# Four-head graph attention over a dense adjacency, then residual layer norm

A Trainium2 kernel in raw Bass, and a series of changes to it. Each change is traced through the code, then its result is given.

The kernel projects x for all four heads at once, then walks four chunks of 1024 output rows as 128 groups, each pairing one head with four 128-node source tiles. The sync engine streams adjacency rows in; the vector engine converts them to fp8, the tensor engine turns them, and the scalar and vector engines store them in `edges`. For each group the scalar engine, joined in most groups by the vector engine, writes the score comparison to `above`, and the vector engine forms `imat` and, for most groups, `jmat`. The tensor engine multiplies these into PSUM by weights split into three bf16 parts, and the vector engine joins the sums and finishes normalisation with help from Pool. Counting semaphores such as `i_ready`, `j_ready`, `group_summed` and `start_read_dve` order the engines, and `link` orders dependent instructions within one engine.

## The reference

~~~python
import numpy as np
import jax
import jax.numpy as jnp
def _softmax(x, axis=-1):
    return jax.nn.softmax(x, axis=axis)
def _gelu(x):
    return jax.nn.gelu(x, approximate=True)
def _silu(x):
    return jax.nn.silu(x)
def _sigmoid(x):
    return jax.nn.sigmoid(x)
def _layernorm(x, axis=-1, eps=1e-05):
    m = jnp.mean(x, axis=axis, keepdims=True)
    v = jnp.var(x, axis=axis, keepdims=True)
    return (x - m) / jnp.sqrt(v + eps)
def _scatter_add(tgt, idx, src, axis=0):
    return tgt.at[idx].add(src)
def _segment_sum(src, seg, n):
    return jax.ops.segment_sum(src, seg, n)
kernel_name = 'mk_adj_resnorm_d1_adj_r2_04494c'
def setup_inputs(seed: int=0):
    np.random.seed(seed)
    _w = jnp.asarray
    def _rec_inputs():
        import jax
        import jax.numpy as jnp
        _gk = jax.random.key(seed)
        x = -0.001003 + 1 * jax.random.normal(jax.random.fold_in(_gk, 1), (4096, 128), jnp.float32)
        _a = jax.random.bernoulli(jax.random.fold_in(_gk, 2), 0.00390625, (4096, 4096))
        adj = _a.astype(jnp.int32)
        return (x, adj)
    x, adj = _rec_inputs()
    def _L0_gnn_setup():
        import jax, jax.numpy as jnp
        import numpy as np
        IN_FEATURES = 128
        OUT_FEATURES = 128
        N_HEADS = 4
        N_HIDDEN = OUT_FEATURES // N_HEADS
        N_NODES = 3072
        SLOPE = 0.01
        MASK_VAL = -9000000000000000.0
        key = jax.random.key(seed)
        k1, k2, k3, k4 = jax.random.split(key, 4)
        h = jax.random.normal(k1, (N_NODES, IN_FEATURES), dtype=jnp.float32)
        adj_mat = jax.random.randint(k2, (N_NODES, N_NODES), 0, 2, dtype=jnp.int32)
        W = jax.random.normal(k3, (IN_FEATURES, N_HIDDEN * N_HEADS), dtype=jnp.float32) * (1.414 * np.sqrt(2.0 / (IN_FEATURES + N_HIDDEN * N_HEADS)))
        a = jax.random.normal(k4, (N_HEADS, 2 * N_HIDDEN, 1), dtype=jnp.float32) * (1.414 * np.sqrt(2.0 / (2 * N_HIDDEN + 1)))
        return {'h': h, 'adj_mat': adj_mat, 'W': W, 'a': a}
    _L0_gnn_all = _L0_gnn_setup()
    _L0_gnn_in = {k: v for k, v in _L0_gnn_all.items() if k in ('W', 'a')}
    del _L0_gnn_all
    return {'x': x, 'adj': adj, 'L0_gnn_W': _L0_gnn_in['W'], 'L0_gnn_a': _L0_gnn_in['a']}
def reference(x, adj, L0_gnn_W, L0_gnn_a):
    import jax
    import jax.numpy as jnp
    def _L0_gnn_ref(h, adj_mat, W, a):
        import jax, jax.numpy as jnp
        import numpy as np
        IN_FEATURES = 128
        OUT_FEATURES = 128
        N_HEADS = 4
        N_HIDDEN = OUT_FEATURES // N_HEADS
        N_NODES = 3072
        SLOPE = 0.01
        MASK_VAL = -9000000000000000.0
        n_nodes = h.shape[0]
        ht = (h @ W).reshape(n_nodes, N_HEADS, N_HIDDEN).transpose(1, 0, 2)
        src = jnp.einsum('hnd,hd->hn', ht, a[:, :N_HIDDEN, 0])
        tgt = jnp.einsum('hnd,hd->hn', ht, a[:, N_HIDDEN:, 0])
        e = src[:, :, None] + tgt[:, None, :]
        e = jnp.where(e >= 0, e, SLOPE * e)
        e = jnp.where(adj_mat[None, :, :] > 0, e, MASK_VAL)
        attn = jax.nn.softmax(e, axis=-1)
        h_prime = jnp.einsum('hnm,hmd->hnd', attn, ht)
        return h_prime.transpose(1, 0, 2).reshape(n_nodes, OUT_FEATURES)
    x = _layernorm(x + _L0_gnn_ref(x, adj, L0_gnn_W, L0_gnn_a), axis=-1)
    return x
_drawn_inputs = setup_inputs
def setup_inputs(seed=0):
    import zlib
    import numpy as np
    out = dict(_drawn_inputs(seed))
    spreads = {}
    factors = {}
    for name, (base, spread) in spreads.items():
        noise = np.random.default_rng([zlib.crc32(name.encode()), seed]).standard_normal(out[name].shape)
        drawn = base * np.exp(spread * noise) if base else spread * noise
        out[name] = jnp.asarray(drawn.astype(out[name].dtype))
    for name, factor in factors.items():
        out[name] = (out[name] * factor).astype(out[name].dtype)
    return out
~~~

## The kernel

This version passes the check below.

~~~python
import concourse.bass as bass
from concourse import mybir
from contextlib import ExitStack
def graph_attention_residual_norm(
    nc: bass.Bass,
    x: bass.AP,
    adj: bass.AP,
    W: bass.AP,
    a: bass.AP,
    score_rows: bass.AP,
    out: bass.AP,
):
    fp32 = mybir.dt.float32
    bf16 = mybir.dt.bfloat16
    fp8 = mybir.dt.float8e4
    i32 = mybir.dt.int32
    u32 = mybir.dt.uint32
    u8 = mybir.dt.uint8
    ALU = mybir.AluOpType
    ACT = mybir.ActivationFunctionType
    AX = mybir.AxisListType
    N, F = x.shape
    H = a.shape[0]
    D = F // H
    K = D + 1
    PARTS = 3
    KP = PARTS * K
    P = 128
    R = 2
    B = N // (P * R)
    T = B * R
    GT = 4
    GB = GT // R
    G = T // GT
    CH = 1024
    NCH = N // CH
    NT = CH // P
    HB = B // 2
    HALF = N // 2
    STEPS = 2 * NT
    GROUPS = H * G
    ALLG = NCH * GROUPS
    ACC = 6
    PER = 2
    BANK = 512
    NB_ACC = NT // PER
    READS = NB_ACC // 2
    DVE_TILES = ((1, 1, 1, 1, 0), (1, 0), (1, 0), (1,))
    BY_MATMUL = ((0, 0, 1), (0, 0, 1), (0, 0, 1), (0, 0, 0, 0, 1))
    ACT_STORES = tuple(range(0, STEPS, 2))
    CONVERT_FROM, CONVERT_SPAN = 0, GROUPS - 6
    TURN_LAG = 0
    CONVERT_FROM_0, CONVERT_SPAN_0 = 10, GROUPS - 11
    DVE_STORE_LAG, ACT_STORE_LAG = 4, 6
    JOIN_AT = 2
    FINISH_AT = (4, 6)
    X_AT = 10
    SROW_AFTER = 6
    FIRST_CONVERT = (-1, 0, 1, 1, 2, 2, 3, 3)
    FIRST_TURN = (0, 0, 1, 1, 2, 2, 3, 3)
    FIRST_STORE = (0, 1, 2, 2, 3, 3, 4, 4)
    FIRST_BY_ACT = 4
    SPLIT_AT = (None, 1, 4, 7)
    SPLIT_DVE_LAG, SPLIT_ACT_LAGS = 2, (3, 5, 6)
    BIG = float(2 ** 60)
    TINY = float(2.0 ** -100)
    EPS = 1e-5
    CSLOTS, ISLOTS, JSLOTS = 4, 3, 3
    EDGE, I_SHIFT = -0.125, 5
    XSUMS = N // BANK
    HALF_STEPS = NT
    PROJ_CONVERT = {2: 1, 8: 2, 13: 3}
    PROJ_TURN = {4: 0, 9: 1, 14: 2}
    PROJ_STORE = {7: 0, 12: 1}
    EARLY = HALF_STEPS
    convert_at, turn_at, store_at = {}, {}, {}
    for k in range(EARLY, STEPS):
        i = k - EARLY
        convert_at.setdefault(FIRST_CONVERT[i], []).append(k)
        turn_at.setdefault(FIRST_TURN[i], []).append(k)
        store_at.setdefault(FIRST_STORE[i], []).append(k)
    for k in range(STEPS, NCH * STEPS):
        c, i = k // STEPS, k % STEPS
        start, span = (CONVERT_FROM_0, CONVERT_SPAN_0) if c == 1 else (CONVERT_FROM, CONVERT_SPAN)
        at = (c - 1) * GROUPS + start + i * span // (STEPS - 1)
        convert_at.setdefault(at, []).append(k)
        turn_at.setdefault(at + TURN_LAG, []).append(k)
        needed = c * GROUPS + (0 if i < HALF_STEPS else G // 2)
        by = (at + ACT_STORE_LAG, needed + 1) if i in ACT_STORES else (at + DVE_STORE_LAG, needed - 1)
        store_at.setdefault(min(by), []).append(k)
    def dve_tiles(g):
        tiles = DVE_TILES[g // GROUPS]
        return tiles[g % len(tiles)]
    def j_by_matmul(g):
        which = BY_MATMUL[g // GROUPS]
        return bool(which[g % len(which)])
    def act_stores(k):
        return k < FIRST_BY_ACT or k >= STEPS and k % STEPS in ACT_STORES
    def stores_before(k, by_act):
        return sum(act_stores(i) == by_act for i in range(k))
    act_before = [0]
    dve_before = [0]
    j_groups = [g for g in range(ALLG) if not j_by_matmul(g)]
    j_before = [0]
    for g in range(ALLG):
        act_before.append(act_before[-1] + GT - dve_tiles(g))
        dve_before.append(dve_before[-1] + dve_tiles(g))
        j_before.append(j_before[-1] + (not j_by_matmul(g)))
    def bank_of(s, j):
        return ((s % H) * NB_ACC + j) % ACC
    def reads_before(s, j):
        had = [(s0, j0) for s0 in range(s) for j0 in range(NB_ACC) if bank_of(s0, j0) == bank_of(s, j)]
        return had[-1][0] * READS + had[-1][1] // 2 + 1 if had else None
    ctx = ExitStack()
    with ctx:
        def sb(name, shape, dt):
            return ctx.enter_context(nc.sbuf_tensor(name, shape, dt))
        def pb(name, shape, dt):
            return ctx.enter_context(nc.psum_tensor(name, shape, dt))
        def sem(name):
            return ctx.enter_context(nc.semaphore(name))
        adj_rows = sb("adj_rows", [P, 2, HALF], i32)
        edge_rows = sb("edge_rows", [P, 2, HALF], fp8)
        edges = sb("edges", [P, 2, G, GB * CH * R], u8)
        above = sb("above", [P, CSLOTS, GB * CH * R], u8)
        ij = sb("ij", [P, ISLOTS + JSLOTS, GB * CH * R], u8)
        imat, jmat = ij[:, 0:ISLOTS, :], ij[:, ISLOTS:, :]
        weights = sb("weights", [P, T + 1, H, 2 * KP], bf16)
        srow = sb("srow", [P, 2, CH], fp32)
        heads = sb("heads", [P, NT, H, K], fp32)
        joined = sb("joined", [P, NT, 2, K], fp32)
        y = sb("y", [P, NT, F], fp32)
        rden = sb("rden", [P, NT, H], fp32)
        stats = sb("stats", [P, NT, 6], fp32)
        moments = sb("moments", [P, NT, 2], fp32)
        rstd = sb("rstd", [P, NT], fp32)
        power = sb("power", [P, NT], fp32)
        ident = sb("ident", [P, P], fp32)
        ident16 = sb("ident16", [P, P], bf16)
        ones = sb("ones", [P, P], bf16)
        onesf = sb("onesf", [H, P], fp32)
        wraw = sb("wraw", [P, F], fp32)
        avec = sb("avec", [P, H, 2, D], fp32)
        wprod = sb("wprod", [P, H, 2, D], fp32)
        wa = sb("wa", [P, 2, H], fp32)
        wx = sb("wx", [P, H * K + H], fp32)
        xsum = sb("xsum", [P, XSUMS], fp32)
        t = sb("t", [P, T, H], fp32)
        tneg = sb("tneg", [P, T, H], fp32)
        tbig = sb("tbig", [P, T, H], fp32)
        eA = sb("eA", [P, T, H], fp32)
        eB = sb("eB", [P, T, H], fp32)
        ab = sb("ab", [P, T, H, 2], fp32)
        tmax = sb("tmax", [P, H], fp32)
        tcol = sb("tcol", [H, 1], fp32)
        tdiag = sb("tdiag", [H, H], fp32)
        tall = sb("tall", [P, H], fp32)
        meanw = sb("meanw", [P, H, K], fp32)
        split = sb("split", [P, T * K], fp32)
        s_all = sb("s_all", [P, H, T], fp32)
        s_turned = sb("s_turned", [H * T, P], fp32)
        early = edges[:, 1, :, :].rearrange("p g c -> p (g c)").bitcast(fp32)
        WIDE = H * K + H
        features = early[:, 0:T * WIDE].rearrange("p (t c) -> p t c", t=T)
        h1 = features[:, :, 0:H * K].rearrange("p t (h k) -> p t h k", h=H)
        unsplit = [early[:, T * WIDE + i * T * K:T * WIDE + (i + 1) * T * K] for i in range(3)] + [split[:, :]]
        xq = above[:, :, :].rearrange("p s c -> p (s c)").bitcast(fp32)[:, 0:T * F].rearrange(
            "p (b r f) -> p b r f", b=B, r=R)
        xT = ij[:, :, :].rearrange("p s c -> p (s c)").bitcast(fp32)[:, 0:T * F]
        def split_a(h):
            return unsplit[h % 2].rearrange("p (t k) -> p t k", k=K)
        def split_b(h):
            return unsplit[2 + h % 2].rearrange("p (t k) -> p t k", k=K)
        def part_of(h, side, part):
            return weights[:, 0:T, h, side * KP + part * K:side * KP + (part + 1) * K]
        acc_all = pb("acc_all", [P, ACC, PER, BANK // PER], fp32)
        acc = acc_all[:, :, :, 0:2 * KP]
        tr = [pb(f"tr{i}", [P, 2 * BANK], bf16) for i in range(2)]
        def columns(i, j):
            first = (i // R) * CH * R + i % R
            if j is None:
                return slice(first, first + CH * R - R + 1, R)
            return slice(first + j * P * R, first + (j + 1) * P * R - R + 1, R)
        def start_bank(u):
            return acc_all[:, u % ACC, :, :].rearrange("p j c -> p (j c)")
        U_XT = 0
        U_PROJ = U_XT + N // BANK
        U_S = U_PROJ + T // 2
        U_TMAX = U_S + 1
        U_TALL = U_TMAX + 1
        U_MEAN = U_TALL + 1
        U_ALL = U_MEAN + 1
        VECTOR_READS = tuple(range(U_PROJ + 1, U_S, 2)) + (U_TMAX, U_TALL, U_MEAN)
        x_in = [sem(f"x_in{i}") for i in range(2)]
        w_in, a_in, y_in = sem("w_in"), sem("a_in"), sem("y_in")
        adj_in = [sem(f"adj_in{i}") for i in range(2)]
        srow_in = [sem(f"srow_in{i}") for i in range(2)]
        s_out, y_out = sem("s_out"), sem("y_out")
        ident_ready, consts_ready = sem("ident_ready"), sem("consts_ready")
        pool_chain = sem("pool_chain")
        dve_chain = sem("dve_chain")
        wx_ready = sem("wx_ready")
        start_filled = sem("start_filled")
        start_read_act = sem("start_read_act")
        start_read_dve = sem("start_read_dve")
        s_ready = sem("s_ready")
        tmax_ready, tdiag_ready = sem("tmax_ready"), sem("tdiag_ready")
        t_ready = sem("t_ready")
        exp_in, exp_done = sem("exp_in"), sem("exp_done")
        a_residual1, a_residual2 = sem("a_residual1"), sem("a_residual2")
        b_product = sem("b_product")
        b_residual1, b_residual2 = sem("b_residual1"), sem("b_residual2")
        b_high = sem("b_high")
        a_middle, b_middle = sem("a_middle"), sem("b_middle")
        a_split, b_split = sem("a_split"), sem("b_split")
        mean_split = sem("mean_split")
        rows_converted = sem("rows_converted")
        words_turned = sem("words_turned")
        stored_act, stored_dve = sem("stored_act"), sem("stored_dve")
        act_above, dve_above = sem("act_above"), sem("dve_above")
        i_ready, j_ready = sem("i_ready"), sem("j_ready")
        group_summed = sem("group_summed")
        sums_read = sem("sums_read")
        rden_ready, added = sem("rden_ready"), sem("added")
        moments_ready, rstd_ready, y_normed = sem("moments_ready"), sem("rstd_ready"), sem("y_normed")
        def store_place(k):
            c, n, half = k // STEPS, k % NT, k // NT % 2
            blocks = edges[:, c % 2, :, :].rearrange("p g (b x) -> p (g b) x", b=GB)
            return blocks[:, half * HB:(half + 1) * HB, n * P * R:(n + 1) * P * R]
        def start_was_read(eng, u):
            by_dve = sum(v <= u for v in VECTOR_READS)
            if u in VECTOR_READS:
                eng.wait_ge(start_read_dve, by_dve)
            else:
                eng.wait_ge(start_read_act, u + 1 - by_dve)
        def heads_are_split(eng):
            eng.wait_ge(exp_in, 2)
            eng.wait_ge(a_split, H)
            eng.wait_ge(b_split, H)
        def was_stored(eng, k):
            eng.wait_ge(stored_act if act_stores(k) else stored_dve, stores_before(k + 1, act_stores(k)))
        block = ctx.enter_context(nc.Block())
        x_tiles = x.rearrange("(b q r) f -> q b (r f)", q=P, r=R)
        x_rows = x.rearrange("(c b q r) f -> c q b r f", c=NCH, q=P, r=R)
        out_rows = out.rearrange("(c b q r) f -> c q b r f", c=NCH, q=P, r=R)
        y_rows = y[:, :, :].rearrange("p (b r) f -> p b r f", r=R)
        adj_tiles = adj.rearrange("(b q r) m -> b r q m", q=P, r=R)
        @block.sync
        def _(sp):
            for i in range(2):
                sp.dma_start(xq[:, i * HB:(i + 1) * HB, :, :].rearrange("p b r f -> p b (r f)"),
                             x_tiles[:, i * HB:(i + 1) * HB, :]).then_inc(x_in[i], 16)
            sp.dma_start(wraw[:, :], W).then_inc(w_in, 16)
            sp.dma_start(avec[:, :, :, :].rearrange("p h k d -> p (h k d)"),
                         a.rearrange("h e o -> (h e o)").partition_broadcast(P)).then_inc(a_in, 16)
            def load_adj(k):
                if k >= 2:
                    sp.wait_ge(rows_converted, k - 1)
                n, half = k // STEPS * NT + k % NT, k // NT % 2
                sp.dma_start(adj_rows[:, k % 2, :],
                             adj_tiles[n // R, n % R, :, half * HALF:(half + 1) * HALF]).then_inc(adj_in[k % 2], 16)
            def load_srow(s):
                c, h = s // H, s % H
                if s >= 2:
                    sp.wait_ge(act_above, act_before[(s - 1) * G])
                    sp.wait_ge(dve_above, dve_before[(s - 1) * G])
                sp.dma_start(srow[:, s % 2, :],
                             score_rows[h, c * CH:(c + 1) * CH].partition_broadcast(P)).then_inc(srow_in[s % 2], 16)
            for k in range(SROW_AFTER):
                load_adj(k)
            sp.wait_ge(s_out, 16)
            load_srow(0)
            load_srow(1)
            for k in range(SROW_AFTER, EARLY + len(convert_at[-1]) + 2):
                load_adj(k)
            sp.dma_start(y_rows, x_rows[0]).then_inc(y_in, 16)
            for g in range(ALLG):
                c, gc, s = g // GROUPS, g % GROUPS, g // G
                if g % G == 0 and s >= 1 and s + 1 < NCH * H:
                    load_srow(s + 1)
                for k in convert_at.get(g, ()):
                    if k + 2 < NCH * STEPS:
                        load_adj(k + 2)
                if gc == X_AT and c:
                    sp.wait_ge(y_normed, c)
                    sp.dma_start(out_rows[c - 1], y_rows).then_inc(y_out, 16)
                    sp.wait_ge(y_out, 16 * c)
                    sp.dma_start(y_rows, x_rows[c]).then_inc(y_in, 16)
            sp.wait_ge(y_normed, NCH)
            sp.dma_start(out_rows[NCH - 1], y_rows).then_inc(y_out, 16)
            sp.wait_ge(y_out, 16 * NCH)
        @block.gpsimd
        def _(pool):
            made = [0]
            def link(ins):
                made[0] += 1
                ins.then_inc(pool_chain, 1)
                pool.wait_ge(pool_chain, made[0])
            link(pool.memset(ident[:, :], 0.0))
            pool.affine_select(out=ident[:, :], in_=ident[:, :], compare_op=ALU.not_equal, fill=1.0,
                               base=0, pattern=[[-1, P]], channel_multiplier=1).then_inc(ident_ready, 1)
            pool.wait_ge(ident_ready, 1)
            link(pool.tensor_copy(ident16[:, :], ident[:, :]))
            link(pool.memset(ones[:, :], 1.0))
            link(pool.memset(power[:, :], -0.5))
            link(pool.memset(meanw[:, :, :], 0.0))
            pool.memset(onesf[:, :], 1.0).then_inc(consts_ready, 1)
            pool.wait_ge(exp_done, 2)
            link(pool.tensor_scalar(eB[:, :, :], eB[:, :, :], -1.0, 0.0, ALU.mult, ALU.add))
            for h in range(H):
                if h >= 2:
                    pool.wait_ge(b_split, h - 1)
                pool.tensor_tensor(split_b(h), h1[:, :, h, :],
                                   eB[:, :, h:h + 1].broadcast_to([P, T, K]), ALU.mult).then_inc(b_product, 1)
                for part in range(2):
                    pool.wait_ge((b_high, b_middle)[part], h + 1)
                    pool.tensor_tensor(split_b(h), split_b(h), part_of(h, 1, part),
                                       ALU.subtract).then_inc((b_residual1, b_residual2)[part], 1)
            for c in range(NCH):
                pool.wait_ge(moments_ready, c + 1)
                link(pool.tensor_scalar(rstd[:, :], moments[:, :, 1], 1.0, EPS, ALU.mult, ALU.add))
                pool.tensor_tensor(rstd[:, :], rstd[:, :], power[:, :], ALU.pow).then_inc(rstd_ready, 1)
        @block.scalar
        def _(act):
            def store_edges(k):
                act.wait_ge(words_turned, k + 1)
                c = k // STEPS
                if c == 1:
                    heads_are_split(act)
                if c >= 2:
                    act.wait_ge(group_summed, (c - 1) * GROUPS)
                act.copy(store_place(k).bitcast(fp32), tr[k % 2][:, :].bitcast(fp32).rearrange("p (b n) -> p b n", b=HB)
                         ).then_inc(stored_act, 1)
            for k in range(N // BANK):
                act.wait_ge(start_filled, U_XT + k + 1)
                nc.scalar.activation(xT[:, k * BANK:(k + 1) * BANK], start_bank(U_XT + k), ACT.Identity,
                                     accum_out=xsum[:, k:k + 1]).then_inc(start_read_act, 1)
            for p in range(T // 2):
                if p % 2 == 0:
                    act.wait_ge(start_filled, U_PROJ + p + 1)
                    act.copy(features[:, 2 * p:2 * p + 2, :].rearrange("p t c -> p (t c)"),
                             start_bank(U_PROJ + p)[:, 0:2 * WIDE]).then_inc(start_read_act, 1)
                if p in PROJ_STORE:
                    store_edges(PROJ_STORE[p])
            act.wait_ge(start_filled, U_S + 1)
            act.copy(s_turned[:, :], start_bank(U_S)[:, 0:P]).then_inc(start_read_act, 1)
            start_was_read(act, U_S)
            act.dma_start(score_rows.rearrange("h (t q) -> (h t) q", q=P), s_turned[:, :]).then_inc(s_out, 16)
            for k in range(len(PROJ_STORE), 4):
                store_edges(k)
            act.wait_ge(exp_in, 1)
            nc.scalar.activation(eA[:, :, :], eA[:, :, :], ACT.Exp).then_inc(exp_done, 1)
            nc.scalar.activation(eB[:, :, :], eB[:, :, :], ACT.Exp, scale=0.01).then_inc(exp_done, 1)
            act.wait_ge(exp_in, 2)
            nc.scalar.activation(ab[:, :, :, :], ab[:, :, :, :], ACT.Exp).then_inc(exp_done, 1)
            def round_a(h, part):
                act.wait_ge((a_residual1, a_residual2)[part - 1], h + 1)
                act.copy(part_of(h, 0, part), split_a(h)).then_inc((a_middle, a_split)[part - 1], 1)
            def round_b(h, part):
                act.wait_ge((b_product, b_residual1, b_residual2)[part], h + 1)
                act.copy(part_of(h, 1, part), split_b(h)).then_inc((b_high, b_middle, b_split)[part], 1)
            def compare(g, tiles):
                h, b, s = g // G % H, g % G, g // G
                for i in tiles:
                    nc.scalar.activation(above[:, g % CSLOTS, columns(i, None)], srow[:, s % 2, :], ACT.Sigmoid,
                                         bias=tbig[:, b * GT + i, h:h + 1], scale=BIG).then_inc(act_above, 1)
            round_b(0, 0)
            round_a(0, 1)
            act.wait_ge(t_ready, 1)
            act.wait_ge(srow_in[0], 16)
            mine = [(g, i) for g in range(2) for i in range(GT - dve_tiles(g))]
            rounds = [(round_b, 1), (round_a, 2), (round_b, 2)]
            for at, (g, i) in enumerate(mine):
                compare(g, (i,))
                if at < len(rounds):
                    rounds[at][0](0, rounds[at][1])
            for g in range(ALLG):
                s = g // G
                if g >= 2:
                    if g % G == 0:
                        act.wait_ge(srow_in[s % 2], 16 * (s // 2 + 1))
                    if g >= CSLOTS:
                        act.wait_ge(i_ready, g - CSLOTS + 1)
                    compare(g, range(GT - dve_tiles(g)))
                for k in store_at.get(g, ()):
                    if act_stores(k):
                        store_edges(k)
                for hs in range(1, H):
                    for part in range(PARTS):
                        if g == SPLIT_AT[hs] + SPLIT_ACT_LAGS[part]:
                            round_b(hs, part)
                            if part < PARTS - 1:
                                round_a(hs, part + 1)
        @block.vector
        def _(dve):
            made = [0]
            def link(ins):
                made[0] += 1
                ins.then_inc(dve_chain, 1)
                dve.wait_ge(dve_chain, made[0])
            def convert(k):
                dve.wait_ge(adj_in[k % 2], 16 * (k // 2 + 1))
                if k >= 2:
                    dve.wait_ge(words_turned, k - 1)
                nc.vector.tensor_scalar(edge_rows[:, k % 2, :], adj_rows[:, k % 2, :], 0.0, EDGE,
                                        ALU.is_gt, ALU.mult, saturate=False).then_inc(rows_converted, 1)
            def store_edges(k):
                dve.wait_ge(words_turned, k + 1)
                c = k // STEPS
                if c == 1:
                    heads_are_split(dve)
                if c >= 2:
                    dve.wait_ge(group_summed, (c - 1) * GROUPS)
                nc.vector.tensor_copy(store_place(k).bitcast(u32), tr[k % 2][:, :].bitcast(u32).rearrange("p (b n) -> p b n", b=HB)
                                      ).then_inc(stored_dve, 1)
            dve.wait_ge(w_in, 16)
            dve.wait_ge(a_in, 16)
            w3 = wraw[:, :].rearrange("p (h d) -> p h d", h=H)
            link(nc.vector.tensor_tensor(wprod[:, :, :, :], w3.unsqueeze(2).broadcast_to([P, H, 2, D]),
                                         avec[:, :, :, :], ALU.mult))
            link(nc.vector.tensor_reduce(wa[:, :, :].rearrange("p k h -> p h k"), wprod[:, :, :, :], AX.X, ALU.add))
            by_head = wx[:, 0:H * K].rearrange("p (h k) -> p h k", h=H)
            nc.vector.tensor_copy(by_head[:, :, 0:D], w3)
            nc.vector.tensor_copy(by_head[:, :, D], wa[:, 1, :])
            nc.vector.tensor_copy(wx[:, H * K:], wa[:, 0, :]).then_inc(wx_ready, 1)
            convert(0)
            for p in range(T // 2):
                if p % 2:
                    dve.wait_ge(start_filled, U_PROJ + p + 1)
                    nc.vector.tensor_copy(features[:, 2 * p:2 * p + 2, :].rearrange("p t c -> p (t c)"),
                                          start_bank(U_PROJ + p)[:, 0:2 * WIDE]).then_inc(start_read_dve, 1)
                if p in PROJ_CONVERT:
                    convert(PROJ_CONVERT[p])
            start_was_read(dve, U_S - 2)
            start_was_read(dve, U_S - 1)
            nc.vector.tensor_copy(s_all[:, :, :].rearrange("p h t -> p t h"),
                                  features[:, :, H * K:]).then_inc(s_ready, 1)
            link(nc.vector.tensor_copy(t[:, :, :], h1[:, :, :, D]))
            nc.vector.tensor_reduce(tmax[:, :], t[:, :, :].rearrange("p t h -> p h t"), AX.X,
                                    ALU.max).then_inc(tmax_ready, 1)
            nc.vector.memset(h1[:, :, :, D], 1.0)
            dve.wait_ge(start_filled, U_TMAX + 1)
            link(nc.vector.tensor_reduce(tcol[:, :], start_bank(U_TMAX)[0:H, 0:P], AX.X, ALU.max))
            nc.vector.tensor_scalar(tdiag[:, :], ident[0:H, 0:H], tcol[:, :], None,
                                    ALU.mult).then_inc(tdiag_ready, 1)
            dve.sem_inc(start_read_dve, 1)
            dve.wait_ge(start_filled, U_TALL + 1)
            nc.vector.tensor_copy(tall[:, :], start_bank(U_TALL)[:, 0:H]).then_inc(start_read_dve, 1)
            start_was_read(dve, U_TALL)
            for to in (eA, eB):
                last = nc.vector.tensor_tensor(to[:, :, :], t[:, :, :],
                                               tall[:, :].unsqueeze(1).broadcast_to([P, T, H]), ALU.subtract)
            last.then_inc(exp_in, 1)
            nc.vector.tensor_scalar(tneg[:, :, :], t[:, :, :], -1.0, None, ALU.mult)
            nc.vector.tensor_scalar(tbig[:, :, :], t[:, :, :], BIG, None, ALU.mult).then_inc(t_ready, 1)
            dve.wait_ge(start_filled, U_S + 1)
            s_th = s_all[:, :, :].rearrange("p h t -> p t h")
            link(nc.vector.tensor_tensor(s_th, s_th, tall[:, :].unsqueeze(1).broadcast_to([P, T, H]),
                                         ALU.add))
            nc.vector.tensor_scalar(ab[:, :, :, 0], s_th, 0.99, 0.0, ALU.mult, ALU.min)
            nc.vector.tensor_scalar(ab[:, :, :, 1], s_th, -0.99, 0.0, ALU.mult,
                                    ALU.min).then_inc(exp_in, 1)
            def compare(g):
                h, b, s = g // G % H, g % G, g // G
                n = dve_tiles(g)
                if n and b < 2:
                    dve.wait_ge(srow_in[s % 2], 16 * (s // 2 + 1))
                if n and g >= CSLOTS:
                    dve.wait_ge(i_ready, g - CSLOTS + 1)
                for i in range(GT - n, GT):
                    nc.vector.tensor_scalar(above[:, g % CSLOTS, columns(i, None)], srow[:, s % 2, :],
                                            tneg[:, b * GT + i, h:h + 1], None, ALU.is_ge).then_inc(dve_above, 1)
            def split_head(h, part):
                if part == 0:
                    if h >= 2:
                        dve.wait_ge(a_split, h - 1)
                    link(nc.vector.tensor_tensor(split_a(h), h1[:, :, h, :],
                                                 eA[:, :, h:h + 1].broadcast_to([P, T, K]), ALU.mult))
                    link(nc.vector.tensor_copy(part_of(h, 0, 0), split_a(h)))
                else:
                    dve.wait_ge(a_middle, h + 1)
                nc.vector.tensor_tensor(split_a(h), split_a(h), part_of(h, 0, part),
                                        ALU.subtract).then_inc((a_residual1, a_residual2)[part], 1)
            convert(4)
            dve.wait_ge(exp_done, 1)
            split_head(0, 0)
            split_head(0, 1)
            convert(5)
            store_edges(4)
            dve.wait_ge(consts_ready, 1)
            dve.wait_ge(start_filled, U_MEAN + 1)
            link(nc.vector.tensor_scalar(meanw[0:XSUMS, :, :].rearrange("p h k -> p (h k)"),
                                         start_bank(U_MEAN)[0:XSUMS, 0:H * K], TINY, None,
                                         ALU.mult))
            dve.sem_inc(start_read_dve, 1)
            link(nc.vector.memset(meanw[0:XSUMS, :, D], TINY * (N // XSUMS)))
            both = weights[:, T, :, :].rearrange("p h (z c k) -> p h z c k", z=2, k=K)
            for part in range(PARTS):
                link(nc.vector.tensor_copy(both[:, :, :, part, :], meanw[:, :, :].unsqueeze(2).broadcast_to([P, H, 2, K])))
                if part < PARTS - 1:
                    link(nc.vector.tensor_tensor(meanw[:, :, :], meanw[:, :, :], both[:, :, 0, part, :], ALU.subtract))
            nc.vector.sem_inc(mean_split, 1)
            convert(6)
            store_edges(5)
            compare(0)
            convert(7)
            store_edges(6)
            for k in convert_at[-1]:
                convert(k)
            store_edges(7)
            def make_i(g):
                c, b = g // GROUPS, g % G
                dve.wait_ge(act_above, act_before[g + 1])
                dve.wait_ge(dve_above, dve_before[g + 1])
                if g % GROUPS in (0, G // 2):
                    steps = STEPS * c + (HALF_STEPS if g % GROUPS == 0 else STEPS)
                    dve.wait_ge(stored_act, stores_before(steps, True))
                    if stores_before(steps, False):
                        dve.wait_ge(stored_dve, stores_before(steps, False))
                if g == 0:
                    dve.wait_ge(start_filled, U_ALL)
                if g >= ISLOTS:
                    dve.wait_ge(group_summed, g - ISLOTS + 1)
                nc.vector.scalar_tensor_tensor(imat[:, g % ISLOTS, :].bitcast(u32),
                                               above[:, g % CSLOTS, :].bitcast(u32), I_SHIFT,
                                               edges[:, c % 2, b, :].bitcast(u32), ALU.logical_shift_left,
                                               ALU.bitwise_and).then_inc(i_ready, 1)
            def make_j(g):
                c, b = g // GROUPS, g % G
                n = j_before[g]
                dve.wait_ge(i_ready, g + 1)
                if n >= JSLOTS:
                    dve.wait_ge(group_summed, j_groups[n - JSLOTS] + 1)
                nc.vector.tensor_tensor(jmat[:, n % JSLOTS, :].bitcast(u32), imat[:, g % ISLOTS, :].bitcast(u32),
                                        edges[:, c % 2, b, :].bitcast(u32), ALU.bitwise_xor).then_inc(j_ready, 1)
            def join(s):
                c, h = s // H, s % H
                dve.wait_ge(group_summed, (s + 1) * G)
                for i in range(READS):
                    first = bank_of(s, 2 * i)
                    view = acc[:, first:first + 2, :, :].rearrange("p b j (z c k) -> p (b j) z k c", z=2, k=K)
                    nc.vector.tensor_reduce(joined[:, i * NT // READS:(i + 1) * NT // READS, :, :], view, AX.X,
                                            ALU.add).then_inc(sums_read, 1)
                dve.wait_ge(sums_read, (s + 1) * READS)
                if s == 0:
                    dve.wait_ge(exp_done, 3)
                rows = ab[:, c * NT:(c + 1) * NT, h, :]
                link(nc.vector.tensor_tensor(joined[:, :, :, :], joined[:, :, :, :],
                                             rows.unsqueeze(3).broadcast_to([P, NT, 2, K]), ALU.mult))
                link(nc.vector.tensor_tensor(heads[:, :, h, :], joined[:, :, 0, :], joined[:, :, 1, :], ALU.add))
            def finish(c, part):
                if part == 0:
                    link(nc.vector.reciprocal(rden[:, :, :], heads[:, :, :, D]))
                    link(nc.vector.tensor_tensor(heads[:, :, :, 0:D], heads[:, :, :, 0:D],
                                                 rden[:, :, :].unsqueeze(3).broadcast_to([P, NT, H, D]), ALU.mult))
                    dve.wait_ge(y_in, 16 * (c + 1))
                    y4 = y[:, :, :].rearrange("p j (h d) -> p j h d", h=H)
                    link(nc.vector.tensor_tensor(y4, y4, heads[:, :, :, 0:D], ALU.add))
                    for j in range(NT):
                        last = nc.vector.bn_stats(stats[:, j, :], y[:, j, :])
                    link(last)
                    for j in range(NT):
                        last = nc.vector.bn_aggr(moments[:, j, :], stats[:, j, :])
                    last.then_inc(moments_ready, 1)
                else:
                    dve.wait_ge(rstd_ready, c + 1)
                    for j in range(NT):
                        last = nc.vector.tensor_scalar(y[:, j, :], y[:, j, :], moments[:, j, 0:1], rstd[:, j:j + 1],
                                                       ALU.subtract, ALU.mult)
                    last.then_inc(y_normed, 1)
            for g in range(ALLG):
                c, gc, b, s = g // GROUPS, g % GROUPS, g % G, g // G
                if g + 1 < ALLG:
                    compare(g + 1)
                for k in store_at.get(g, ()):
                    if not act_stores(k):
                        store_edges(k)
                make_i(g)
                for k in convert_at.get(g, ()):
                    convert(k)
                for hs in range(1, H):
                    for part in range(PARTS - 1):
                        if g == SPLIT_AT[hs] + part * SPLIT_DVE_LAG:
                            split_head(hs, part)
                if b == JOIN_AT and s:
                    join(s - 1)
                if not j_by_matmul(g):
                    make_j(g)
                if c and gc in FINISH_AT:
                    finish(c - 1, FINISH_AT.index(gc))
            join(NCH * H - 1)
            finish(NCH - 1, 0)
            finish(NCH - 1, 1)
        @block.tensor
        def _(pe):
            def turn_words(k):
                pe.wait_ge(rows_converted, k + 1)
                if k >= 2:
                    was_stored(pe, k - 2)
                for b in range(HB):
                    last = nc.tensor.transpose(tr[k % 2][:, b * P:(b + 1) * P],
                                               edge_rows[:, k % 2, b * P * R:(b + 1) * P * R].bitcast(bf16),
                                               ident16[:, :])
                last.then_inc(words_turned, 1)
            def free_bank(u):
                if u >= ACC:
                    start_was_read(pe, u - ACC)
                return start_bank(u)
            pe.wait_ge(ident_ready, 1)
            for k in range(N // BANK):
                pe.wait_ge(x_in[2 * k // (N // BANK)], 16)
                to = free_bank(U_XT + k)
                for i in range(GT):
                    last = nc.tensor.transpose(to[:, i * P:(i + 1) * P], xq[:, k * GB + i // R, i % R, :], ident[:, :])
                last.then_inc(start_filled, 1)
            pe.wait_ge(wx_ready, 1)
            pe.wait_ge(consts_ready, 1)
            for p in range(T // 2):
                if p in PROJ_TURN:
                    turn_words(PROJ_TURN[p])
                to = free_bank(U_PROJ + p)
                start_was_read(pe, U_XT + p // 2)
                for z in range(2):
                    k = 2 * p + z
                    last = nc.tensor.matmul(to[:, z * WIDE:(z + 1) * WIDE], xT[:, k * P:(k + 1) * P], wx[:, :],
                                            start=True, stop=True)
                last.then_inc(start_filled, 1)
            to = free_bank(U_S)
            pe.wait_ge(s_ready, 1)
            nc.tensor.transpose(to[:, 0:P], s_all[:, :, :].rearrange("p h t -> p (h t)"),
                                ident[:, :]).then_inc(start_filled, 1)
            to = free_bank(U_TMAX)
            pe.wait_ge(tmax_ready, 1)
            nc.tensor.transpose(to[0:H, 0:P], tmax[:, :], ident[:, :]).then_inc(start_filled, 1)
            to = free_bank(U_TALL)
            pe.wait_ge(tdiag_ready, 1)
            nc.tensor.matmul(to[:, 0:H], onesf[:, :], tdiag[:, :], start=True, stop=True).then_inc(start_filled, 1)
            nc.tensor.matmul(free_bank(U_MEAN)[0:XSUMS, 0:H * K], xsum[:, :],
                             wx[:, 0:H * K], start=True, stop=True).then_inc(start_filled, 1)
            for k in range(len(PROJ_TURN), EARLY):
                turn_words(k)
            for u in range(U_ALL - ACC, U_ALL):
                start_was_read(pe, u)
            for g in range(ALLG):
                c, gc, h, b, s = g // GROUPS, g % GROUPS, g // G % H, g % G, g // G
                for k in turn_at.get(g, ()):
                    turn_words(k)
                if b == 0 and c == 0:
                    if h == 0:
                        pe.wait_ge(mean_split, 1)
                    pe.wait_ge(a_split, h + 1)
                    pe.wait_ge(b_split, h + 1)
                pe.wait_ge(i_ready, g + 1)
                if not j_by_matmul(g):
                    pe.wait_ge(j_ready, j_before[g + 1])
                for j in range(NT):
                    bank = bank_of(s, j // PER)
                    if b == 0 and j % PER == 0:
                        had = reads_before(s, j // PER)
                        if had:
                            pe.wait_ge(sums_read, had)
                        nc.tensor.matmul(acc[:, bank, :, :], ones[:, :],
                                         weights[:, T, h, :].unsqueeze(1).broadcast_to([P, PER, 2 * KP]),
                                         start=True, stop=False, skip_group_check=True)
                    to = acc[:, bank, j % PER, :]
                    for i in range(GT):
                        k = b * GT + i
                        cols = columns(i, j)
                        i_m = imat[:, g % ISLOTS, cols].bitcast(fp8)
                        if j_by_matmul(g):
                            nc.tensor.matmul(to, i_m, weights[:, k, h, :], start=False, stop=False,
                                             skip_group_check=True)
                            j_m = edges[:, c % 2, b, cols].bitcast(fp8)
                        else:
                            nc.tensor.matmul(to[:, 0:KP], i_m, weights[:, k, h, 0:KP], start=False, stop=False,
                                             skip_group_check=True)
                            j_m = jmat[:, j_before[g] % JSLOTS, cols].bitcast(fp8)
                        last = nc.tensor.matmul(to[:, KP:2 * KP], j_m, weights[:, k, h, KP:2 * KP], start=False,
                                                stop=(b == G - 1 and i == GT - 1), skip_group_check=True)
                last.then_inc(group_summed, 1)
def kernel(x, adj, L0_gnn_W, L0_gnn_a):
    import numpy as np
    import concourse.bacc as bacc
    from concourse.bass_utils import run_bass_kernel_spmd
    nc = bacc.Bacc("TRN2", target_bir_lowering=False, num_devices=1)
    arrays = {"x": x, "adj": adj, "W": L0_gnn_W, "a": L0_gnn_a}
    arrays = {name: np.ascontiguousarray(value) for name, value in arrays.items()}
    args = [nc.dram_tensor(name, v.shape, mybir.dt.from_np(v.dtype), kind="ExternalInput").ap()
            for name, v in arrays.items()]
    heads = arrays["a"].shape[0]
    rows, features = arrays["x"].shape
    score_rows = nc.dram_tensor("score_rows", (heads, rows), mybir.dt.float32, kind="Internal").ap()
    out = nc.dram_tensor("out", (rows, features), mybir.dt.float32, kind="ExternalOutput").ap()
    graph_attention_residual_norm(nc, *args, score_rows, out)
    r = run_bass_kernel_spmd(nc, [arrays], core_ids=[0])
    return r.results[0]["out"]
~~~

## The check

Each version is built for the chip and then run in the instruction-level simulator with its race detector on. The run must end, and the outputs must be finite and agree with the reference within bounds. A version can fail by a data race (a PSUM bank conflict among them), a semaphore race, a deadlock, NaN or inf, wrong values, a read of memory that it has not written, or a refusal by the build. The simulator fills memory that was never written with NaN and refuses most reads of bytes that still belong to an earlier tile.

## Change 1, to the kernel above

~~~diff
--- before.py
+++ after.py
@@ -45,8 +45,8 @@
     BANK = 512
     NB_ACC = NT // PER
     READS = NB_ACC // 2
-    DVE_TILES = ((1, 1, 1, 1, 0), (1, 0), (1, 0), (1,))
-    BY_MATMUL = ((0, 0, 1), (0, 0, 1), (0, 0, 1), (0, 0, 0, 0, 1))
+    DVE_TILES = (1, 1, 1, 1, 0)
+    BY_MATMUL = (0, 0, 1)
     ACT_STORES = tuple(range(0, STEPS, 2))
     CONVERT_FROM, CONVERT_SPAN = 0, GROUPS - 6
     TURN_LAG = 0
@@ -89,11 +89,9 @@
         by = (at + ACT_STORE_LAG, needed + 1) if i in ACT_STORES else (at + DVE_STORE_LAG, needed - 1)
         store_at.setdefault(min(by), []).append(k)
     def dve_tiles(g):
-        tiles = DVE_TILES[g // GROUPS]
-        return tiles[g % len(tiles)]
+        return DVE_TILES[g % len(DVE_TILES)]
     def j_by_matmul(g):
-        which = BY_MATMUL[g // GROUPS]
-        return bool(which[g % len(which)])
+        return bool(BY_MATMUL[g % len(BY_MATMUL)])
     def act_stores(k):
         return k < FIRST_BY_ACT or k >= STEPS and k % STEPS in ACT_STORES
     def stores_before(k, by_act):
@@ -364,12 +362,10 @@
                 for i in tiles:
                     nc.scalar.activation(above[:, g % CSLOTS, columns(i, None)], srow[:, s % 2, :], ACT.Sigmoid,
                                          bias=tbig[:, b * GT + i, h:h + 1], scale=BIG).then_inc(act_above, 1)
-            round_b(0, 0)
-            round_a(0, 1)
             act.wait_ge(t_ready, 1)
             act.wait_ge(srow_in[0], 16)
             mine = [(g, i) for g in range(2) for i in range(GT - dve_tiles(g))]
-            rounds = [(round_b, 1), (round_a, 2), (round_b, 2)]
+            rounds = [(round_b, 0), (round_a, 1), (round_b, 1), (round_a, 2), (round_b, 2)]
             for at, (g, i) in enumerate(mine):
                 compare(g, (i,))
                 if at < len(rounds):
@@ -484,9 +480,9 @@
             convert(4)
             dve.wait_ge(exp_done, 1)
             split_head(0, 0)
-            split_head(0, 1)
             convert(5)
             store_edges(4)
+            split_head(0, 1)
             dve.wait_ge(consts_ready, 1)
             dve.wait_ge(start_filled, U_MEAN + 1)
             link(nc.vector.tensor_scalar(meanw[0:XSUMS, :, :].rearrange("p h k -> p (h k)"),
@@ -572,6 +568,7 @@
                 c, gc, b, s = g // GROUPS, g % GROUPS, g % G, g // G
                 if g + 1 < ALLG:
                     compare(g + 1)
+                make_i(g)
                 for k in store_at.get(g, ()):
                     if not act_stores(k):
                         store_edges(k)
~~~

The change flattens `DVE_TILES` and `BY_MATMUL` to one pattern each, moves head 0's first roundings into `rounds`, issues `split_head(0, 1)` after `store_edges(4)`, and adds a `make_i(g)` call before each group's stores. Two things are to be checked: whether `split_head(0, 1)` and the moved roundings wait on each other without a cycle, and whether `i_ready` counts groups as its waiters assume.

`DVE_TILES` gives the vector engine one tile in groups 0 and 1, so `mine` holds 6 entries for the 5 `rounds`. The scalar engine's waits on `t_ready` and `srow_in[0]` rest on work issued before `split_head(0, 0)`. That call raises `a_residual1`, `round_a(0, 1)` then raises `a_middle`, and only then does `split_head(0, 1)` proceed. `convert(5)` and `store_edges(4)` need no rounding, so no circle forms.

For group 0 the vector engine issues `make_i(0)`, `store_edges(8)`, then `make_i(0)` again, and both calls write all of `imat[:, 0, :]`. The second waits on `act_above`, `dve_above` >= 1, `stored_act` >= 4, `stored_dve` >= 4 and `start_filled` >= 28. The latest vector instruction these cover is `store_edges(7)`, issued before the first call. The Trainium skill (VectorE: DVE Perf Modes) says the drain is no data-visibility fence, so the two writes of `ij` are unordered.

`i_ready` also rises by 2 per group, so it reaches 4 in group 1 and no longer counts groups as its waiters assume. The repeated write comes earlier.

Verdict: it fails with a data race.

Result: the version failed with a data race.

~~~text
RaceCondition: Single-core race (core 0)
WRITE(ij) without proper synchronization with prior op WRITE(ij) which is DVE instruction #54, but this WRITE is only synchronized with DVE instructions through #52.
Prior Instruction I-1149 : DVE TensorScalarPtr wait:S[start_filled]>=28 out=[dt.uint32@ij_set:[[6144, 128], [1, 1024]]] in=[dt.uint32@above_set:[[4096, 128], [1, 1024]], 5, dt.uint32@edges_set:[[16384, 128], [1, 1024]]] op0=AluOpType.logical_shift_left reverse0=False op1=AluOpType.bitwise_and reverse1=False apply_transpose=False is_tensor_scalar_addr=False is_scalar_tensor_tensor=True is_tensor_tensor_scan=False negate_second_output=False  update:S[i_ready]++1
[cut]
~~~

## Change 2, to the kernel above

~~~diff
--- before.py
+++ after.py
@@ -364,12 +364,10 @@
                 for i in tiles:
                     nc.scalar.activation(above[:, g % CSLOTS, columns(i, None)], srow[:, s % 2, :], ACT.Sigmoid,
                                          bias=tbig[:, b * GT + i, h:h + 1], scale=BIG).then_inc(act_above, 1)
-            round_b(0, 0)
-            round_a(0, 1)
             act.wait_ge(t_ready, 1)
             act.wait_ge(srow_in[0], 16)
             mine = [(g, i) for g in range(2) for i in range(GT - dve_tiles(g))]
-            rounds = [(round_b, 1), (round_a, 2), (round_b, 2)]
+            rounds = [(round_b, 0), (round_a, 1), (round_b, 1), (round_a, 2), (round_b, 2)]
             for at, (g, i) in enumerate(mine):
                 compare(g, (i,))
                 if at < len(rounds):
~~~

The change moves `round_b(0, 0)` and `round_a(0, 1)` from before the scalar engine's waits on `t_ready` and `srow_in[0]` into the `rounds` list interleaved with the first compares. Two things are to be checked: whether `mine` has enough entries to issue all five rounds, and whether the waits on `t_ready` and `srow_in[0]` can be met before `b_high` and `a_middle` rise.

Row 0 of `DVE_TILES` is `(1, 1, 1, 1, 0)`, so groups 0 and 1 leave the scalar engine 3 tiles each and `mine` has 6 entries. `rounds` has 5, issued after entries 0 to 4. Each rounding of head 0 is therefore issued exactly once, and `b_high`, `a_middle`, `b_middle`, `a_split` and `b_split` each rise by 1, as the `h + 1` waits assume.

`t_ready` is raised by the `tbig` instruction, which the vector engine issues before `split_head(0, 0)`. `srow_in[0]` needs `s_out`, from a DMA the scalar engine issued earlier, and `rows_converted` >= 4 for `load_adj(5)`, which `convert(3)` in the projection loop supplies. Neither rests on `b_high` or `a_middle`, and the compares of groups 0 and 1 carry no further wait of their own.

`round_b(0, 0)` needs Pool's product, which needs `exp_done` >= 2 from earlier scalar instructions. `round_a(0, 1)` needs `a_residual1` from `split_head(0, 0)`. Pool's subtract and `split_head(0, 1)` are held until these roundings, and the rounds that wait on them, `round_b(0, 1)` and `round_a(0, 2)`, come later in the list, so every wait is met.

Verdict: it passes the check.

Result: the version passed the check.

## Change 3, on top of change 2

~~~diff
--- before.py
+++ after.py
@@ -45,8 +45,8 @@
     BANK = 512
     NB_ACC = NT // PER
     READS = NB_ACC // 2
-    DVE_TILES = ((1, 1, 1, 1, 0), (1, 0), (1, 0), (1,))
-    BY_MATMUL = ((0, 0, 1), (0, 0, 1), (0, 0, 1), (0, 0, 0, 0, 1))
+    DVE_TILES = (1, 1, 1, 1, 0)
+    BY_MATMUL = (0, 0, 1)
     ACT_STORES = tuple(range(0, STEPS, 2))
     CONVERT_FROM, CONVERT_SPAN = 0, GROUPS - 6
     TURN_LAG = 0
@@ -89,11 +89,9 @@
         by = (at + ACT_STORE_LAG, needed + 1) if i in ACT_STORES else (at + DVE_STORE_LAG, needed - 1)
         store_at.setdefault(min(by), []).append(k)
     def dve_tiles(g):
-        tiles = DVE_TILES[g // GROUPS]
-        return tiles[g % len(tiles)]
+        return DVE_TILES[g % len(DVE_TILES)]
     def j_by_matmul(g):
-        which = BY_MATMUL[g // GROUPS]
-        return bool(which[g % len(which)])
+        return bool(BY_MATMUL[g % len(BY_MATMUL)])
     def act_stores(k):
         return k < FIRST_BY_ACT or k >= STEPS and k % STEPS in ACT_STORES
     def stores_before(k, by_act):
~~~

The change replaces the per-chunk tables `DVE_TILES` and `BY_MATMUL` with a single pattern each, indexed by the global group number in every chunk. Two things are to be checked: whether `act_before`, `dve_before` and `j_before` match the tiles and `jmat` groups actually issued, and whether the vector engine's `compare` waits on `srow_in` before its first read of each `srow` slot.

`act_before`, `dve_before` and `j_before` are built by calling `dve_tiles` and `j_by_matmul`, the same functions that size the compare loops and choose `make_j`. Groups 0 to 7 have one zero, at group 4, giving `dve_before[8]` = 7 and `act_before[8]` = 25, which sum to the 32 tiles of the strip. `load_srow` waits on exactly these counts before refilling a slot. `j_by_matmul` is true at every third group, leaving 86 `make_j` calls. `make_j` and the tensor engine both index `jmat` with `j_before[g]`, and the latter waits for `j_before[g + 1]`.

The vector `compare` waits on `srow_in` only where `n and b < 2`. The zeros fall at `g % 5 == 4`, never in two adjacent groups, so at least one of `b` = 0 and `b` = 1 has a vector tile in every strip. Where `b` = 0 has none, at groups 24, 64 and 104, groups 25, 65 and 105 carry the wait. Group 25, for instance, asks `srow_in[1]` for 32. No vector read of a slot precedes its load.

Verdict: it passes the check.

Result: the version passed the check.

## Change 4, to the kernel above

~~~diff
--- before.py
+++ after.py
@@ -443,16 +443,22 @@
             link(nc.vector.tensor_reduce(tcol[:, :], start_bank(U_TMAX)[0:H, 0:P], AX.X, ALU.max))
             nc.vector.tensor_scalar(tdiag[:, :], ident[0:H, 0:H], tcol[:, :], None,
                                     ALU.mult).then_inc(tdiag_ready, 1)
-            dve.sem_inc(start_read_dve, 1)
+            dve.sem_inc(start_read_dve, 2)
+            nc.vector.tensor_scalar(tneg[:, :, :], t[:, :, :], -1.0, None, ALU.mult)
+            nc.vector.tensor_scalar(tbig[:, :, :], t[:, :, :], BIG, None, ALU.mult).then_inc(t_ready, 1)
+            both = weights[:, T, :, :].rearrange("p h (z c k) -> p h z c k", z=2, k=K)
+            for part in range(PARTS):
+                link(nc.vector.tensor_copy(both[:, :, :, part, :], meanw[:, :, :].unsqueeze(2).broadcast_to([P, H, 2, K])))
+                if part < PARTS - 1:
+                    link(nc.vector.tensor_tensor(meanw[:, :, :], meanw[:, :, :], both[:, :, 0, part, :], ALU.subtract))
+            nc.vector.sem_inc(mean_split, 1)
             dve.wait_ge(start_filled, U_TALL + 1)
             nc.vector.tensor_copy(tall[:, :], start_bank(U_TALL)[:, 0:H]).then_inc(start_read_dve, 1)
-            start_was_read(dve, U_TALL)
+            dve.wait_ge(start_read_dve, len(VECTOR_READS))
             for to in (eA, eB):
                 last = nc.vector.tensor_tensor(to[:, :, :], t[:, :, :],
                                                tall[:, :].unsqueeze(1).broadcast_to([P, T, H]), ALU.subtract)
             last.then_inc(exp_in, 1)
-            nc.vector.tensor_scalar(tneg[:, :, :], t[:, :, :], -1.0, None, ALU.mult)
-            nc.vector.tensor_scalar(tbig[:, :, :], t[:, :, :], BIG, None, ALU.mult).then_inc(t_ready, 1)
             dve.wait_ge(start_filled, U_S + 1)
             s_th = s_all[:, :, :].rearrange("p h t -> p t h")
             link(nc.vector.tensor_tensor(s_th, s_th, tall[:, :].unsqueeze(1).broadcast_to([P, T, H]),
~~~

The change computes `tneg` and `tbig` earlier, adds a split of `meanw` into `weights[:, T]` before the `tall` copy, and raises one `start_read_dve` increment to 2, keeping the later mean block. Two things are to be checked: whether the `U_MEAN` bank is read before the tensor engine reuses it, and whether `weights[:, T]` holds the final mean parts when the tensor engine reads it.

Projection reads bring `start_read_dve` to 8, the raised `sem_inc` to 10 and the `tall` copy to 11, so `dve.wait_ge(start_read_dve, len(VECTOR_READS))` still waits for that copy. The tensor engine's wait for `U_MEAN` is also 11, so it no longer covers the read of the mean from bank 27 % 6 = 3. Its next write to that bank belongs to group 0, behind `pe.wait_ge(i_ready, g + 1)`. `make_i(0)` is issued after the later mean block, whose bank read is inside `link`. The two accesses are ordered, as the bank rule of the Trainium skill (PSUM — Partial Sum Buffer) requires.

The early split reads `meanw`, which Pool zeroed before `consts_ready`; the tensor engine waited for that before projecting, and the vector engine waited on the projections. It therefore writes zeros into `weights[:, T]`. `mean_split` reaches 1 early, yet the first read of `weights[:, T]` also waits for `i_ready` >= 1. By then the later block has rewritten all three parts, each copy inside `link`. The reader sees the final mean parts.

Verdict: it passes the check.

Result: the version passed the check.

## Change 5, on top of change 3

~~~diff
--- before.py
+++ after.py
@@ -439,16 +439,22 @@
             link(nc.vector.tensor_reduce(tcol[:, :], start_bank(U_TMAX)[0:H, 0:P], AX.X, ALU.max))
             nc.vector.tensor_scalar(tdiag[:, :], ident[0:H, 0:H], tcol[:, :], None,
                                     ALU.mult).then_inc(tdiag_ready, 1)
-            dve.sem_inc(start_read_dve, 1)
+            dve.sem_inc(start_read_dve, 2)
+            nc.vector.tensor_scalar(tneg[:, :, :], t[:, :, :], -1.0, None, ALU.mult)
+            nc.vector.tensor_scalar(tbig[:, :, :], t[:, :, :], BIG, None, ALU.mult).then_inc(t_ready, 1)
+            both = weights[:, T, :, :].rearrange("p h (z c k) -> p h z c k", z=2, k=K)
+            for part in range(PARTS):
+                link(nc.vector.tensor_copy(both[:, :, :, part, :], meanw[:, :, :].unsqueeze(2).broadcast_to([P, H, 2, K])))
+                if part < PARTS - 1:
+                    link(nc.vector.tensor_tensor(meanw[:, :, :], meanw[:, :, :], both[:, :, 0, part, :], ALU.subtract))
+            nc.vector.sem_inc(mean_split, 1)
             dve.wait_ge(start_filled, U_TALL + 1)
             nc.vector.tensor_copy(tall[:, :], start_bank(U_TALL)[:, 0:H]).then_inc(start_read_dve, 1)
-            start_was_read(dve, U_TALL)
+            dve.wait_ge(start_read_dve, len(VECTOR_READS))
             for to in (eA, eB):
                 last = nc.vector.tensor_tensor(to[:, :, :], t[:, :, :],
                                                tall[:, :].unsqueeze(1).broadcast_to([P, T, H]), ALU.subtract)
             last.then_inc(exp_in, 1)
-            nc.vector.tensor_scalar(tneg[:, :, :], t[:, :, :], -1.0, None, ALU.mult)
-            nc.vector.tensor_scalar(tbig[:, :, :], t[:, :, :], BIG, None, ALU.mult).then_inc(t_ready, 1)
             dve.wait_ge(start_filled, U_S + 1)
             s_th = s_all[:, :, :].rearrange("p h t -> p t h")
             link(nc.vector.tensor_tensor(s_th, s_th, tall[:, :].unsqueeze(1).broadcast_to([P, T, H]),
@@ -480,9 +486,9 @@
             convert(4)
             dve.wait_ge(exp_done, 1)
             split_head(0, 0)
-            split_head(0, 1)
             convert(5)
             store_edges(4)
+            split_head(0, 1)
             dve.wait_ge(consts_ready, 1)
             dve.wait_ge(start_filled, U_MEAN + 1)
             link(nc.vector.tensor_scalar(meanw[0:XSUMS, :, :].rearrange("p h k -> p (h k)"),
~~~

The change moves `tneg` and `tbig` earlier, adds an early `meanw` split with its own `mean_split` increment, raises one `start_read_dve` increment to 2, and puts `split_head(0, 1)` after `store_edges(4)`. Two things are to be checked: whether every read of `weights[:, T]` follows its last write, and whether `start_read_dve` reaching `len(VECTOR_READS)` still leaves the `U_MEAN` bank safe until read.

The early block writes `weights[:, T]` from a `meanw` that still holds Pool's zeros, ordered by `consts_ready` through the projections, and raises `mean_split` to 1. The later block writes the three real parts, each copy inside `link`, before `make_i(0)` is issued. The tensor engine reads `weights[:, T]` only after `pe.wait_ge(i_ready, g + 1)`, so every read follows the last write although `mean_split` was met early.

`start_read_dve` goes 8, 10, then 11 with the `tall` copy, so the vector engine's wait still covers that copy. The tensor engine's wait of 11 for `U_MEAN` no longer covers the read of bank 3. Its next write there is group 0's, again behind `i_ready` >= 1, and the linked mean read precedes `make_i(0)`.

`split_head(0, 1)` needs `a_middle` >= 1. `round_a(0, 1)` supplies it after `split_head(0, 0)`, two compares and `round_b(0, 0)`, none of which waits on `convert(5)` or `store_edges(4)`. That store writes `edges[:, 0]`, while `split_a(0)` lies in `edges[:, 1]`, so the residual is intact.

Verdict: it passes the check.

Result: the version passed the check.
